# A change to a kernel

A Trainium2 kernel in raw Bass. Each change is traced through the code before it is run; then its result is given, and at the end why.

## The inputs

From the reference program:

~~~python
kernel_name = 'mk_conv_seq_d4_conv_nchw512_r2_d4b286'
~~~

The reference program's inputs, by name, type and shape:

~~~text
x: float32 [1, 256, 32, 32]
L0_conv_w_qkv: float32 [384, 256]
L0_conv_w_proj: float32 [256, 128]
L0_conv_b_proj: float32 [256]
L0_conv_pos_bias: float32 [1, 8, 16, 16]
L0_conv_gamma: float32 [256]
L0_conv_beta: float32 [256]
L1_conv_gn_gamma: float32 [256]
L1_conv_gn_beta: float32 [256]
L1_conv_wq: float32 [256, 256]
L1_conv_bq: float32 [256]
L1_conv_wk: float32 [256, 256]
L1_conv_bk: float32 [256]
L1_conv_wv: float32 [256, 256]
L1_conv_bv: float32 [256]
L1_conv_wo: float32 [256, 256]
L1_conv_bo: float32 [256]
L2_conv_gamma: float32 [256]
L2_conv_beta: float32 [256]
L2_conv_w_qkv: float32 [768, 256]
L2_conv_b_qkv: float32 [768]
L2_conv_w_proj: float32 [256, 256]
L2_conv_b_proj: float32 [256]
L3_conv_Wq: float32 [128, 256]
L3_conv_bq: float32 [128]
L3_conv_Wk: float32 [128, 256]
L3_conv_bk: float32 [128]
L3_conv_Wv: float32 [256, 256]
L3_conv_bv: float32 [256]
L3_conv_Ws: float32 [32, 256]
L3_conv_bs: float32 [32]
L3_conv_We: float32 [32, 256]
L3_conv_be: float32 [32]
~~~

## The kernel

This version passes the check below. Parts that the changes do not touch are left out, as marked.

~~~python
from contextlib import ExitStack
import concourse.bass as bass
from concourse import mybir
F32 = mybir.dt.float32
F32R = mybir.dt.float32r
ALU = mybir.AluOpType
ACT = mybir.ActivationFunctionType
AX = mybir.AxisListType
P = 128
C = 256
KC = C // P
N = 1024
HALF = 512
NH = 8
TILES = N // P
DP = 32
LAYERS = 3
HEAD_DIM = (16, 32, 32)
HEADS_B = 4
BLOCKS = 2 * NH // HEADS_B
UNITS_L = BLOCKS * HEADS_B
STEPS = UNITS_L * TILES
LEAD = 16
A_RING = 4
A_FOUR = (9, 45, 45)
B_RING = 3
PAIRS = TILES // 2
E_SLOTS = 34
SUM_UNITS = 6
SUM_SLOTS = 2 * SUM_UNITS + 4
SLOTS = 5
POS_ROWS = 4
SHIFT_ROW = P - 2
NORM_GROUP = 8
EPS_LN = 1e-5
EPS_GN = (None, 1e5, 1e-5)
# ... lines 37 to 40 left out
RES = 16
W_COLS = (3 * 128 + C, 4 * C, 4 * C)
FOLDED = BLOCKS - 1
REC_STEPS = (66, 94, 117)
PER_ROW = HALF // DP
LEAD_GROWTH = (1, 3, 5, 7)
VALUE_STEPS = ((29, 37, 45, 53), (61, 69, 77, 85), (93, 101, 107, 115))
DEN_STEPS = (49, 81, 111)
OBIAS_STEP = 118
LAST_STEP = 124
OUT_STEPS = (112, 114, 121)
POOL_UNITS = 14
def unit_of(j):
    b, u = j // HEADS_B, j % HEADS_B
    g, f = b // 2, b % 2
    return b, u, g, f, HEADS_B * g + u
def lead_of(s):
    return LEAD + sum(step <= s for step in LEAD_GROWTH)
def maxima_at(s):
    return range(s + lead_of(s - 1) if s > -LEAD else 0, min(s + lead_of(s) + 1, STEPS))
def rows_step(j):
    return TILES * j - (10 if j > 2 else 6)
VALUES_AT = {s: (b, k) for b in range(BLOCKS - 1) for k, s in enumerate(VALUE_STEPS[b])}
ROWS_AT = {rows_step(j): j for j in range(UNITS_L)}
def slot_plan():
    free, done, plan, at = list(range(E_SLOTS)), 0, [], {}
    for s in range(STEPS):
        if not free:
            b, k = done // PAIRS, done % PAIRS
            free += [at[32 * b + 8 * u + t] for u in range(HEADS_B) for t in (2 * k, 2 * k + 1)]
            done += 1
        at[s] = free.pop(0)
        plan.append((at[s], done))
    return plan
def sum_slot(j, k):
    return 2 * (j % SUM_UNITS) + k if k < 2 else 2 * SUM_UNITS + 2 * (j % 2) + k - 2
def attention_chain(nc, x, xt, w0, w1, w2, w3, pos_bias, cols, row0, row3, out):
    ctx = ExitStack()
    with ctx:
        def sb(name, shape, dt=F32):
            return ctx.enter_context(nc.sbuf_tensor(name, shape, dt))
        def sem(name):
            return ctx.enter_context(nc.semaphore(name))
        X = sb("X", [P, KC, N])
        att = sb("att", [P, KC, N])
        XN = att
# ... lines 87 to 90 left out
        q_stack = sb("q_stack", [P, SLOTS, N], F32R)
        k_stack = sb("k_stack", [P, SLOTS, N], F32R)
        V = sb("V", [P, TILES, NH * DP])
        E = sb("E", [P, E_SLOTS, HALF])
        SUMS = sb("SUMS", [P, SUM_SLOTS, HALF])
        ones = sb("ones", [P, P])
# ... lines 97 to 101 left out
        W = [W0, W12, W12]
# ... lines 103 to 107 left out
        ident = sb("ident", [P, P])
        group_avg = sb("group_avg", [P, P])
# ... lines 110 to 130 left out
        posH = SUMS[0:NH, 8:10, :].rearrange("p a n -> p (a n)")
        posL = SUMS[0:NH, 10:12, :].rearrange("p a n -> p (a n)")
        Y = SUMS[:, 8:12, :].rearrange("p a (b c) -> p (a b) c", c=C)
        row0_sb = SUMS[:, 0, 0:C]
        XT = E[:, 0:5, :].rearrange("p a n -> p (a n)")[:, 0:TILES * (C + 1)].rearrange("p (t c) -> p t c", t=TILES)
        OUT = E[:, 8:12, :].rearrange("p (c a) n -> p c (a n)", c=KC)
        QK = V
        QK_prod = SUMS[:, 0:2, :].rearrange("p a (t d) -> p (a t) d", d=P)
        QS = att[:, 0, 0:TILES * L3_DIM].rearrange("p (t d) -> p t d", t=TILES)
# ... lines 140 to 145 left out
        banks = ctx.enter_context(nc.psum_tensor("banks", [P, 8, HALF], F32))
        S, M, PV = banks[:, 0:6, :], banks[:, 6, :], banks[:, 7, :]
        B = banks[:, 0:B_RING, :]
        A = banks[:, B_RING:B_RING + A_RING, :]
        B_PROJ, GAM, BET = [(0, 1), (12, 13), (24, 25)], [(2, 3), (14, 15), (26, 27)], [(4, 5), (16, 17), (28, 29)]
        BQ, BK, BV = [None, (6, 7), (18, 19)], [None, (8, 9), (20, 21)], [None, (10, 11), (22, 23)]
        BE = 30
        x_in, cols_in, w_in, w_v, w_o, pos_dma, row_in, out_dma = (
            [sem(f"x_in{i}") for i in range(2)], sem("cols_in"), [sem(f"w_in{l}") for l in range(4)], sem("w_v"),
            sem("w_o"), sem("pos_dma"), sem("row_in"), sem("out_dma"))
        const_set, ones_set, v_ones, stacks_clear = sem("const_set"), sem("ones_set"), sem("v_ones"), sem("stacks_clear")
        pool_chain, dve_chain = sem("pool_chain"), sem("dve_chain")
        pos_late = [sem(f"pos_late{i}") for i in range(NH - SLOTS)]
        pos_ready, pos_rows, one_rows_in = sem("pos_ready"), sem("pos_rows"), sem("one_rows_in")
        xn_ready = sem("xn_ready")
        proj_done, v_out, high_ready, split_ready = sem("proj_done"), sem("v_out"), sem("high_ready"), sem("split_ready")
        stack_dma = [sem(f"stack_dma{h}") for h in range(NH)]
        half_dma = sem("half_dma")
        second_dma = [sem(f"second_dma{h}") for h in range(HEADS_B)]
        a_done, a_used = sem("a_done"), sem("a_used")
# ... lines 166 to 191 left out
        UNITS = [[("q", 0, 0), ("k", 0, 0), ("k", 0, 1), ("q", 0, 1), ("v", 0, 4), ("v", 4, 4)]]
# ... lines 193 to 197 left out
        V0 = [sum(sum(x[0] == "v" for x in u) for u in UNITS[:l]) for l in range(LAYERS)]
        def qk_count(l, n):
            return QK0[l] + sum(x[0] != "v" for x in UNITS[l][:n + 1])
        def v_count(l, n):
            return V0[l] + sum(x[0] == "v" for x in UNITS[l][:n + 1])
        EARLY = (6, 4, 4)
        LATE_PE = [{}] + 2 * [{-15 + 2 * i: (4 + i // 2, i % 2) for i in range(16)}]
        LATE_ACT = [{}] + 2 * [{5: 8, 9: 9, 13: 10, 17: 11}]
        LATE_DVE = [{}] + 2 * [{7: 8, 11: 9, 15: 10, 19: 11}]
        def proj_bank(n):
            return (B[:, 0, :], B[:, 1, :], PV[:, :], M[:, :])[n] if n < 4 else (PV[:, :], M[:, :])[n % 2]
        def stack_count(l):
            return 16 * 6 * (l + 1)
        def second_count(l):
            return 16 * 3 * (l + 1)
        def half_count(l):
            return 16 * 3 * (l + 1)
        def maxima_tile(i):
            r = i % TILES
            return (r % 4, r // 4) if i < TILES else (r // 2, r % 2)
        def slot_of(h):
            return h % SLOTS
        E_PLAN = slot_plan()
        PAIRS_L = BLOCKS * PAIRS
        POOL_FIRST = (HEADS_B * (BLOCKS - 1), 0, 0)
        DVE_SUMS_L = (UNITS_L - POOL_UNITS) * (TILES - 1)
        def den_groups(l, b, k=1):
            return 2 * BLOCKS * l + 2 * b + k + 1 - 2 * (BLOCKS - 1)
        def dma_count(l, j):
            return 16 * (l * POOL_UNITS // 2 - (l > 0) * POOL_FIRST[0] // 2 + (j - POOL_FIRST[l]) // 2 + 1)
        def sum_count(l, j, k):
            return PAIRS * (l * POOL_UNITS - (l > 0) * POOL_FIRST[0] + j - POOL_FIRST[l]) + k + 1
        def unit_sum_count(l, j, t):
            return DVE_SUMS_L * l + (TILES - 1) * (j - POOL_UNITS) + t
        DENS_IN_RING = (0, BLOCKS - 2, BLOCKS - 2)
        def ring_of_rows(l, j):
            at = rows_step(j)
            return j + max(at, 0) + sum(d < at for d in DEN_STEPS[:DENS_IN_RING[l]])
        def ring_of_scores(l, s):
            return s + sum(rows_step(j) <= s for j in range(UNITS_L)) + sum(d < s for d in DEN_STEPS[:DENS_IN_RING[l]])
        def ring_of_den(l, b):
            return ring_of_scores(l, DEN_STEPS[b]) + 1
        def den_bank(l, b):
            return B[:, ring_of_den(l, b) % B_RING, :] if b < DENS_IN_RING[l] else M
        IN_RING = []
# ... lines 243 to 246 left out
        def maxima_plan(l):
            plan, last = [], {}
            for i in range(STEPS):
                bank = i % 3 if i < A_FOUR[l] else (i - A_FOUR[l] + 3) % A_RING
                plan.append((bank, last.get(bank)))
                last[bank] = i
            return plan
        A_PLAN = [maxima_plan(l) for l in range(LAYERS)]
        PV_OUTS = BLOCKS - 1
        DEN_OUTS = BLOCKS - 1
        def den_count(l, b):
            return DEN_OUTS * (l - 1) + b + 1
        def pv_count(l, b):
            return PV_OUTS * l + b + 1
        p0 = 3 * HEAD_DIM[0]
        OUT_BANK = (3, 5, 4, 0)
        QKS_BANK, XT_BANK = (1, 2), (3, 4)
        KE_BANK = (5, 0)
        FINAL = (1, 2, 3, 4)
        UNIT_ORDER = (0, 2, 1, 3)
        TURNED = (0, 1, 2, 3)
        def token_out(t):
            return S[:, t // 2, C * (t % 2):C * (t % 2 + 1)] if t < TILES // 2 else S[:, t - 2, 0:C]
        def token_pair_out(pair):
            return S[:, pair, :].rearrange("p (t c) -> p t c", c=C) if pair < 2 else S[:, 2 * pair - 2:2 * pair, 0:C]
        QUARTER = HALF // 2
        rec_rows = nc.dram_tensor("rec_rows", (P, PER_ROW), F32, kind="Internal").ap()
        block = ctx.enter_context(nc.Block())
        def head_row(l, h):
            return 16 * h if l == 0 else DP * (h % 4)
        first, second, both = slice(0, HALF), slice(HALF, N), slice(0, N)
        HIGH_Q, LOW_Q = ((0, qH), (1, qH)), ((2, qL),)
        HIGH_K, LOW_K = ((0, kH), (2, kH)), ((1, kL),)
        def load_q(eng, l, h, cs, done, parts=HIGH_Q + LOW_Q):
            p, d, slot = head_row(l, h), HEAD_DIM[l], slot_of(h)
            for blk, src in parts:
                eng.dma_start(q_stack[d * blk:d * (blk + 1), slot, cs].bitcast(F32),
                              src[p:p + d, cs].bitcast(F32)).then_inc(done, 16)
        def load_k(eng, l, h, cs, done, parts=HIGH_K + LOW_K):
            p, d, slot = head_row(l, h), HEAD_DIM[l], slot_of(h)
            for blk, src in parts:
                eng.dma_start(k_stack[d * blk:d * (blk + 1), slot, cs].bitcast(F32),
                              src[p:p + d, cs].bitcast(F32)).then_inc(done, 16)
        @block.sync
        def _(sp):
            sp.dma_start(W0[:, :, 0:2 * P], w0[:, :, 0:2 * P]).then_inc(w_in[0], 16)
            for half in range(2):
                sp.dma_start(X[:, :, HALF * half:HALF * (half + 1)],
                             x[:, :, HALF * half:HALF * (half + 1)].rearrange("c p n -> p c n")).then_inc(x_in[half], 16)
            sp.dma_start(W0[:, :, 2 * P:], w0[:, :, 2 * P:]).then_inc(w_v, 16)
            sp.wait_ge(stacks_clear, 3)
            def shift_rows(l, j):
                m = UNITS_L * l + j
                _, _, _, f, h = unit_of(j)
                sp.wait_ge(rows_out, m + 1)
                sp.dma_start(q_stack[SHIFT_ROW:P, slot_of(h), HALF * f:HALF * (f + 1)].bitcast(F32)
                             .rearrange("r (t c) -> r t c", t=4),
                             mHL[:, m % 2, :].bitcast(F32)).then_inc(shift_dma[m % 2], 16)
            def fold_sums(l, b):
                if l == 0:
                    sp.wait_ge(pv_out, pv_count(l, b))
                    src, row = pv_sb, DP // 2
                else:
                    sp.wait_ge(den_out, den_count(l, b))
                    src, row = den_sb, 0
                sp.dma_start(den_in[:, :], src[row:P:DP, :].rearrange("u (d n) -> u d n", n=PER_ROW)).then_inc(dens_folded, 16)
            def reciprocal_rows(l, b):
                sp.wait_ge(recs_folded, FOLDED * l + b + 1)
                sp.wait_ge(recs_spread, 16 * (FOLDED * l + b))
                sp.dma_start(rec_rows, rec_out[:, :]).then_inc(recs_rows, 16)
            def spread_reciprocals(l, b):
                sp.wait_ge(recs_rows, 16 * (FOLDED * l + b + 1))
                sp.wait_ge(att_ready, FOLDED * l + b)
                sp.wait_ge(att_tail, 2 * l)
                sp.dma_start(rec_sb[:, :],
                             rec_rows.rearrange("(u o d) n -> u o (d n)", u=HEADS_B, o=1)
                             .to_broadcast([HEADS_B, DP, HALF])).then_inc(recs_spread, 16)
            for l in range(LAYERS):
                if l:
                    sp.wait_ge(b_done, STEPS * l)
                sp.wait_ge(high_ready, QK0[l] + 1)
                load_q(sp, l, 0, first, stack_dma[0], HIGH_Q)
                sp.wait_ge(split_ready, QK0[l] + 1)
                load_q(sp, l, 0, first, stack_dma[0], LOW_Q)
                for half, cs, done in ((0, first, stack_dma[0]), (1, second, half_dma)):
                    sp.wait_ge(high_ready, QK0[l] + 2 + half)
                    load_k(sp, l, 0, cs, done, HIGH_K)
                    sp.wait_ge(split_ready, QK0[l] + 2 + half)
                    load_k(sp, l, 0, cs, done, LOW_K)
                for h in (1, 2):
                    load_q(sp, l, h, first, stack_dma[h])
                    load_k(sp, l, h, both, stack_dma[h])
                shift_rows(l, 0)
                load_q(sp, l, 3, first, stack_dma[3])
                load_k(sp, l, 3, both, stack_dma[3])
                sp.wait_ge(split_ready, QK0[l] + 4)
                for h in (0, 1):
# ... lines 344 to 349 left out
                if l == 0:
                    sp.dma_start(W12[:, :, :], w1).then_inc(w_in[1], 16)
                    sp.dma_start(bias3[:, :], row3.to_broadcast([P, L3_COLS])).then_inc(row_in, 16)
                    sp.dma_start(row0_sb, row0.to_broadcast([P, C])).then_inc(xt_in, 16)
                if l == 1:
                    sp.dma_start(W3[:, :, :], w3).then_inc(w_in[3], 16)
# ... lines 356 to 359 left out
                for h in range(4, NH):
                    if h >= SLOTS:
                        shift_rows(l, h + 1)
                        sp.wait_ge(b_done, STEPS * l + 32 + TILES * (h - SLOTS + 1))
                    load_q(sp, l, h, both, stack_dma[h])
                    load_k(sp, l, h, both, stack_dma[h])
# ... lines 366 to 388 left out
                             OUT[:, n // 2, HALF * (n % 2):HALF * (n % 2 + 1)]).then_inc(out_dma, 16)
            sp.wait_ge(out_dma, 64)
        @block.gpsimd
        def _(pool):
            pool.dma_start(pos_in[:, :, :], pos_bias[0]).then_inc(pos_dma, 16)
            pool.memset(ones[:, :], 1.0).then_inc(ones_set, 1)
            pool.memset(k_stack[:, :, :].bitcast(F32), 0.0).then_inc(stacks_clear, 1)
            pool.wait_ge(ones_set, 1)
            pool.wait_ge(stacks_clear, 3)
            for dst, r in ((q_stack, p0), (k_stack, p0 + 2), (k_stack, SHIFT_ROW)):
                pool.dma_start(dst[r:r + 2, :, :].bitcast(F32), ones[0:2 * SLOTS * N // P, :]).then_inc(one_rows_in, 16)
            pool.memset(ident[:, :], 0.0).then_inc(pool_chain, 1)
            pool.memset(V[:, :, :], 1.0).then_inc(v_ones, 1)
            pool.memset(group_avg[:, :], 1.0 / NORM_GROUP).then_inc(pool_chain, 1)
            pool.memset(eps[:, 0:1], EPS_LN).then_inc(const_set, 1)
            pool.memset(eps[:, 1:2], EPS_GN[1]).then_inc(const_set, 1)
            pool.memset(eps[:, 2:3], EPS_GN[2]).then_inc(const_set, 1)
            pool.wait_ge(pool_chain, 2)
            pool.affine_select(out=ident[:, :], in_=ident[:, :], compare_op=ALU.not_equal, fill=1.0, base=0,
                               pattern=[[-1, P]], channel_multiplier=1).then_inc(const_set, 1)
            ga = group_avg[:, :].rearrange("p (g j) -> p g j", j=NORM_GROUP)
            pool.affine_select(out=ga, in_=ga, compare_op=ALU.is_ge, fill=0.0, base=0,
                               pattern=[[-NORM_GROUP, P // NORM_GROUP], [0, NORM_GROUP]],
                               channel_multiplier=1).then_inc(pool_chain, 1)
            pool.wait_ge(pool_chain, 3)
            pool.affine_select(out=ga, in_=ga, compare_op=ALU.is_ge, fill=0.0, base=NORM_GROUP - 1,
                               pattern=[[NORM_GROUP, P // NORM_GROUP], [0, NORM_GROUP]],
                               channel_multiplier=-1).then_inc(const_set, 1)
            for part, src in enumerate((posH, posL)):
                pool.wait_ge(pos_ready, part + 1)
                for dst, r in ((q_stack, p0 + 2 + part), (k_stack, p0 + part)):
                    pool.dma_start(dst[r:r + 1, 0:SLOTS, :].bitcast(F32), src[0:SLOTS, :]).then_inc(pos_rows, 16)
            def load_pos(h):
                pool.wait_ge(b_done, 32 + TILES * (h - SLOTS + 1))
                for part, src in enumerate((posH, posL)):
                    for dst, r in ((q_stack, p0 + 2 + part), (k_stack, p0 + part)):
                        pool.dma_start(dst[r:r + 1, slot_of(h), :].bitcast(F32), src[h:h + 1, :]).then_inc(pos_late[h - SLOTS], 16)
            def normalise(l, b):
                g, f = b // 2, b % 2
                pool.wait_ge(recs_spread, 16 * (FOLDED * l + b + 1))
                pool.wait_ge(pv_out, pv_count(l, b))
                pool.tensor_tensor(att[:, g, HALF * f:HALF * (f + 1)], pv_sb[:, :], rec_sb[:, :],
                                   ALU.mult).then_inc(att_ready, 1)
# ... lines 432 to 463 left out
        def _(act):
            act.dma_start(col[:, :], cols).then_inc(cols_in, 16)
            act.wait_ge(ones_set, 1)
            act.activation(q_stack[:, 2:SLOTS, :],
                           ones[:, 0:1].to_broadcast([P, (SLOTS - 2) * N]).rearrange("p (h n) -> p h n", n=N),
                           ACT.Copy, scale=0.0).then_inc(stacks_clear, 1)
            def project_out(l, n):
                kind, c, half = UNITS[l][n]
                act.wait_ge(proj_done, UNIT0[l] + n + 1)
                src = proj_bank(n)
                if kind == "v":
                    t, tiles = c, half
                    if l == 0:
                        act.activation(V[:, t:t + tiles, :].rearrange("p t (h d) -> p t h d", d=DP)[:, :, :, 0:16],
                                       src.rearrange("p (t h d) -> p t h d", t=tiles, d=16),
                                       ACT.Copy).then_inc(v_out, 1)
                    else:
                        act.activation(V[:, t:t + tiles, :], src.rearrange("p (t d) -> p t d", t=tiles),
                                       ACT.Copy).then_inc(v_out, 1)
                    return
                high = (qH if kind == "q" else kH)[:, HALF * half:HALF * (half + 1)]
                if c:
                    act.wait_ge(half_dma, half_count(l))
                    for h in range(HEADS_B):
                        act.wait_ge(stack_dma[h], stack_count(l))
                        if kind == "q":
                            act.wait_ge(second_dma[h], second_count(l))
                scale = 0.25 if kind == "q" and l == 0 else 1.0
                bias = 0.0
                if l:
                    i = (BQ if kind == "q" else BK)[l][c]
                    bias = col[:, i:i + 1]
                act.activation(high, src, ACT.Identity, bias=bias, scale=scale).then_inc(high_ready, 1)
            def shift_out(l, j):
                m = UNITS_L * l + j
                act.wait_ge(rows_done, m + 1)
                if m >= 2:
                    act.wait_ge(shift_dma[m % 2], 16 * (m // 2))
                act.activation(mHL[:, m % 2, :], B[0:8, ring_of_rows(l, j) % B_RING, 0:P], ACT.Copy).then_inc(rows_out, 1)
            def probabilities(l, s):
                v = STEPS * l + s
                slot, freed = E_PLAN[s]
                if freed:
                    act.wait_ge(pv_done, PAIRS_L * l + freed)
                if freed and l:
                    b, k = (freed - 1) // PAIRS, (freed - 1) % PAIRS
                    act.wait_ge(sum_ready, sum_count(l, HEADS_B * (b + 1) - 1, k))
                act.wait_ge(b_done, v + 1)
                act.activation(E[:, slot, :], B[:, ring_of_scores(l, s) % B_RING, :], ACT.Exp,
                               scale=1.0 if l == 0 else float(HEAD_DIM[l]) ** -0.5).then_inc(e_ready, 1)
            def numerators_out(l, b):
                act.wait_ge(pv_done, PAIRS_L * l + PAIRS * (b + 1))
                act.wait_ge(att_ready, FOLDED * l + b)
                act.activation(pv_sb[:, :], PV[:, :], ACT.Copy).then_inc(pv_out, 1)
            def denominators_out(l, b):
                act.wait_ge(den_done, den_groups(l, b))
                act.wait_ge(dens_folded, 16 * (FOLDED * l + b))
                act.activation(den_sb[:, :], den_bank(l, b), ACT.Copy).then_inc(den_out, 1)
            NUMERATORS_AT = [{57: 0, 89: 1, 118 if l else 113: 2} for l in range(LAYERS)]
            DENOMINATORS_AT = [{}] + 2 * [{DEN_STEPS[0]: 0, DEN_STEPS[1]: 1, 113: 2}]
            for l in range(LAYERS):
                if l == 0:
                    act.wait_ge(cols_in, 16)
                if l == 1:
                    for half in range(2):
                        tiles = slice(TILES // 2 * half, TILES // 2 * (half + 1))
                        act.wait_ge(token_ready, TILES // 2 * (half + 1))
                        act.activation(rstd8[:, 0, tiles], token_mv[:, tiles, 1], ACT.Sqrt, bias=eps[:, 0:1]).then_inc(sd_ready, 1)
                    for i, u in enumerate(UNIT_ORDER):
                        c, cs = u // 2, slice(HALF * (u % 2), HALF * (u % 2 + 1))
                        act.wait_ge(y_turned, i + 1)
                        act.activation(X[:, c, cs], S[:, TURNED[i], :], ACT.Identity, scale=col[:, GAM[0][c]:GAM[0][c] + 1],
                                       bias=col[:, BET[0][c]:BET[0][c] + 1]).then_inc(ln_out, 1)
                if l:
# ... lines 538 to 541 left out
                for n in range(6):
                    if l == 0 and n == 4:
                        act.wait_ge(v_ones, 1)
                    project_out(l, n)
                shift_out(l, 0)
# ... lines 547 to 554 left out
                    if s in NUMERATORS_AT[l]:
                        numerators_out(l, NUMERATORS_AT[l][s])
                    if s in DENOMINATORS_AT[l]:
                        denominators_out(l, DENOMINATORS_AT[l][s])
                if l < 2:
                    if l == 0:
                        act.wait_ge(const_set, 5)
                    else:
                        act.wait_ge(eps_read, 2)
                    act.activation(spare[:, 0:1], eps[:, 0:1], ACT.Sqrt).then_inc(eps_read, 1)
            act.wait_ge(pv_done, PAIRS_L * LAYERS)
            act.wait_ge(sum_ready, sum_count(LAYERS - 1, POOL_UNITS - 1, PAIRS - 1))
            act.wait_ge(unit_sums, DVE_SUMS_L * LAYERS)
            act.activation(XT[:, :, C:C + 1], ones[:, 0:TILES].rearrange("p (t o) -> p t o", o=1), ACT.Copy).then_inc(xt_used, 1)
            for t in range(TILES):
                act.wait_ge(xt_done, t + 1)
                act.activation(XT[:, t, 0:C], S[:, XT_BANK[t % 2], 0:C], ACT.Copy).then_inc(xt_used, 1)
            act.wait_ge(gate_sums, TILES)
            act.activation(gate[:, 1, :], gate[:, 0, :], ACT.Exp, scale=-1.0 / 128).then_inc(gate_exp, 1)
            def key_out(half):
                cs = slice(HALF * half, HALF * (half + 1))
                act.wait_ge(ke_done, half + 1)
                act.activation(Ke[:, cs], S[L3_DIM:2 * L3_DIM, KE_BANK[half], :], ACT.Identity,
                               bias=col[L3_DIM:2 * L3_DIM, BE:BE + 1]).then_inc(ke_used, 1)
                act.activation(ke_stack[:, cs], S[0:L3_STACK, KE_BANK[half], :], ACT.Identity,
                               bias=col[0:L3_STACK, BE:BE + 1]).then_inc(ke_used, 1)
# ... lines 581 to 586 left out
            for u in (1, 3):
                act.wait_ge(vo_done, u + 1)
                act.activation(OUT[:, u // 2, HALF:N], S[:, FINAL[u], :], ACT.Copy).then_inc(fin_act, 1)
        @block.vector
        def _(dve):
            chain = [0]
            def link(ins):
                chain[0] += 1
                ins.then_inc(dve_chain, 1)
                dve.wait_ge(dve_chain, chain[0])
            dve.memset(q_stack[:, 0:2, :].bitcast(F32), 0.0).then_inc(stacks_clear, 1)
            dve.wait_ge(pos_dma, 16)
            pv_rows = pos_v[:, :, :].rearrange("p (y two) x -> p y two x", two=2)
            link(dve.tensor_scalar(pos_t[:, 0:RES, :], pos_in[:, :, :], 0.25, None, ALU.mult))
            link(dve.tensor_scalar(pos_t[:, RES:2 * RES, :], pos_in[:, :, :], 0.75, None, ALU.mult))
            quarter, most = pos_t[:, 0:RES, :], pos_t[:, RES:2 * RES, :]
            link(dve.tensor_tensor(pv_rows[:, 1:RES, 0, :], most[:, 1:RES, :], quarter[:, 0:RES - 1, :], ALU.add))
            link(dve.tensor_tensor(pv_rows[:, 0:RES - 1, 1, :], most[:, 0:RES - 1, :], quarter[:, 1:RES, :], ALU.add))
# ... lines 605 to 613 left out
            link(dve.tensor_copy(pos_x[:, :, RES - 1, 1], pos_v[:, :, RES - 1]))
            dve.tensor_copy(posH.bitcast(F32R), pos).then_inc(pos_ready, 1)
            dve.wait_ge(pos_ready, 1)
            dve.tensor_tensor(posL.bitcast(F32R), pos, posH, ALU.subtract).then_inc(pos_ready, 1)
            dve.wait_ge(cols_in, 16)
            def split(l, n):
                kind, c, half = UNITS[l][n]
                high, low = (qH, qL) if kind == "q" else (kH, kL)
                cs = slice(HALF * half, HALF * (half + 1))
                if l == 0:
                    scalar, op = (0.25 if kind == "q" else 1.0), ALU.mult
                else:
                    i = (BQ if kind == "q" else BK)[l][c]
                    scalar, op = col[:, i:i + 1], ALU.add
                dve.wait_ge(high_ready, qk_count(l, n))
                dve.scalar_tensor_tensor(out=low[:, cs], in0=proj_bank(n), scalar=scalar, in1=high[:, cs].bitcast(F32),
                                         op0=op, op1=ALU.subtract).then_inc(split_ready, 1)
# ... lines 631 to 650 left out
            def folded_reciprocals(l, b):
                n = FOLDED * l + b
                dve.wait_ge(dens_folded, 16 * (n + 1))
                dve.wait_ge(recs_rows, 16 * n)
                dve.reciprocal(rec_out[:, :], den_in[:, :]).then_inc(recs_folded, 1)
            def add_exps(l, j, t):
                slot, first = sum_slot(j, 0), E[:, E_PLAN[TILES * j][0], :]
                dve.wait_ge(e_ready, STEPS * l + TILES * j + t + 1)
                if t > 1:
                    dve.wait_ge(unit_sums, unit_sum_count(l, j, t - 1))
                elif l:
                    dve.wait_ge(den_done, den_groups(l, BLOCKS - 2))
                dve.tensor_tensor(SUMS[:, slot, :], SUMS[:, slot, :] if t > 1 else first, E[:, E_PLAN[TILES * j + t][0], :],
                                  ALU.add).then_inc(unit_sums, 1)
            def obias_of(l):
                dve.wait_ge(vb_done, l)
                dve.tensor_tensor(obias[:, :], M[:, 0:2], col[:, B_PROJ[l][0]:B_PROJ[l][1] + 1],
                                  ALU.add).then_inc(obias_set, 1)
            def last_block(l):
                dve.wait_ge(den_done, den_groups(l, BLOCKS - 1))
                for part in range(2):
                    cs = slice(QUARTER * part, QUARTER * (part + 1))
                    dve.reciprocal(last_rec[:, cs], M[:, cs]).then_inc(rec_ready, 1)
                dve.wait_ge(pv_done, PAIRS_L * (l + 1))
                for part in range(2):
                    cs = slice(QUARTER * part, QUARTER * (part + 1))
                    dve.wait_ge(rec_ready, 2 * l + part + 1)
                    dve.tensor_tensor(att[:, KC - 1, HALF + QUARTER * part:HALF + QUARTER * (part + 1)], PV[:, cs],
                                      last_rec[:, cs], ALU.mult).then_inc(att_tail, 1)
            def group_norm(l):
                g = gsmall
# ... lines 682 to 698 left out
            def unit_stats(u):
                dve.bn_stats(stats[:, u // 2, u % 2, :],
                             X[:, u // 2, HALF * (u % 2):HALF * (u % 2 + 1)]).then_inc(stats_in, 1)
            def residual_sum(l, i):
                u = UNIT_ORDER[i]
                c, cs = u // 2, slice(HALF * (u % 2), HALF * (u % 2 + 1))
                dve.wait_ge(out_done, 4 * l + i + 1)
                dve.scalar_tensor_tensor(out=X[:, c, cs], in0=S[:, OUT_BANK[u], :], scalar=obias[:, c:c + 1],
                                         in1=X[:, c, cs], op0=ALU.add, op1=ALU.add).then_inc(x_ready, 1)
            def token_sums(pair):
                dve.wait_ge(out_done, pair + 1)
                dve.tensor_tensor(Y[:, 2 * pair:2 * pair + 2, :], token_pair_out(pair),
                                  Y[:, 2 * pair:2 * pair + 2, :], ALU.add).then_inc(y_ready, 1)
                dve.wait_ge(y_ready, pair + 1)
                for t in (2 * pair, 2 * pair + 1):
                    dve.bn_stats(token_stats[:, t, :], Y[:, t, :]).then_inc(token_in, 1)
                for t in (2 * pair, 2 * pair + 1):
                    dve.wait_ge(token_in, t + 1)
                    dve.bn_aggr(token_mv[:, t, :], token_stats[:, t, :]).then_inc(token_ready, 1)
            def token_scale(half):
                tiles = slice(TILES // 2 * half, TILES // 2 * (half + 1))
                dve.wait_ge(sd_ready, half + 1)
                dve.reciprocal(rstd8[:, 1, tiles], rstd8[:, 0, tiles]).then_inc(rstd_ready, 1)
                dve.wait_ge(token_ready, TILES // 2 * (half + 1))
                dve.wait_ge(rstd_ready, half + 1)
                for t in range(TILES // 2 * half, TILES // 2 * (half + 1)):
                    dve.tensor_scalar(Y[:, t, :], Y[:, t, :], token_mv[:, t, 0:1], rstd8[:, 1, t:t + 1],
                                      ALU.subtract, ALU.mult).then_inc(y_scaled, 1)
# ... lines 727 to 766 left out
            dve.wait_ge(row_in, 16)
            dve.tensor_reduce(fold[:, :], ident[:, :].rearrange("p (g d) -> p d g", d=L3_DIM), AX.X, ALU.add).then_inc(fold_set, 1)
            for t in range(TILES):
                b = t % 2
# ... lines 771 to 786 left out
            def key_low(half):
                cs = slice(HALF * half, HALF * (half + 1))
                mid = slice(L3_DIM, 2 * L3_DIM)
                dve.wait_ge(ke_used, 2 * (half + 1))
                dve.tensor_tensor(ke_stack[mid, cs], Ke[:, cs], ke_stack[mid, cs].bitcast(F32),
                                  ALU.subtract).then_inc(ke_ready, 1)
# ... lines 793 to 815 left out
        def _(pe):
            def keep_warm(n):
                for _ in range(n):
                    pe.matmul(PV[:, 0:P], ones[:, :], ones[:, :], start=True, stop=True)
            def projection(l, n, chunks=range(2)):
                kind, c, half = UNITS[l][n]
                src = X if l == 0 else XN
                bank = proj_bank(n)
                if n >= 4 and 0 in chunks:
                    if UNITS[l][n - 2][0] == "v":
                        pe.wait_ge(v_out, v_count(l, n - 2))
                    else:
                        pe.wait_ge(split_ready, qk_count(l, n - 2))
                if kind == "v":
                    t, tiles = c, half
                    wide = HALF // tiles
                    for j in range(tiles):
                        if 2 * j // tiles not in chunks:
                            continue
                        for kc in range(KC):
                            mm = pe.matmul(bank[:, wide * j:wide * (j + 1)],
                                           src[:, kc, P * (t + j):P * (t + j + 1)],
                                           W[l][:, kc, 2 * wide:3 * wide], start=(kc == 0), stop=(kc == KC - 1))
                else:
                    wide = P if l == 0 else C
                    off = (0 if kind == "q" else wide) + P * c
                    for kc in chunks:
                        mm = pe.matmul(bank, W[l][:, kc, off:off + P],
                                       src[:, kc, HALF * half:HALF * (half + 1)],
                                       start=(kc == 0), stop=(kc == KC - 1))
                if 1 in chunks:
                    mm.then_inc(proj_done, 1)
            def scores_for_max(l, i):
# ... lines 849 to 851 left out
                if r == 0:
                    pe.wait_ge(stack_dma[h], stack_count(l))
                    if f and g == 0:
                        pe.wait_ge(second_dma[h], second_count(l))
                    if l == 0 and h >= SLOTS:
                        pe.wait_ge(pos_late[h - SLOTS], 16 * POS_ROWS)
                if i == HEADS_B:
                    pe.wait_ge(half_dma, half_count(l))
                bank, reader = A_PLAN[l][i]
                if reader is not None:
                    pe.wait_ge(a_used, STEPS * l + reader + 1)
                if i == A_FOUR[l]:
                    if l == 0:
                        pe.wait_ge(v_out, v_count(l, 5))
                    else:
                        pe.wait_ge(split_ready, qk_count(l, 11))
                t, half = maxima_tile(i)
                q0, k0 = HALF * f + P * t, HALF * half
                pe.matmul(A[:, bank, :], q_stack[0:SHIFT_ROW, slot, q0:q0 + P],
                          k_stack[0:SHIFT_ROW, slot, k0:k0 + HALF], start=True, stop=True).then_inc(a_done, 1)
            def ring_free(l, i):
                if i < B_RING:
                    return
                kind, at = IN_RING[l][i - B_RING]
                if kind == "den":
                    pe.wait_ge(den_out, den_count(l, at))
                elif kind == "rows":
                    pe.wait_ge(rows_out, UNITS_L * l + at + 1)
                else:
                    pe.wait_ge(e_ready, STEPS * l + at + 1)
            def transpose_max(l, j):
                m = UNITS_L * l + j
                pe.wait_ge(max_split, 3 * (m + 1))
                ring_free(l, ring_of_rows(l, j))
                pe.transpose(B[0:8, ring_of_rows(l, j) % B_RING, 0:P], maxHL[:, m % 2, 1:3, :].rearrange("p a t -> p (a t)").bitcast(F32),
                             ident[:, :]).then_inc(rows_done, 1)
            def scores(l, s):
                j, t = s // TILES, s % TILES
                _, _, _, f, h = unit_of(j)
                m, slot = UNITS_L * l + j, slot_of(h)
                if t == 0:
                    pe.wait_ge(shift_dma[m % 2], 16 * (m // 2 + 1))
                ring_free(l, ring_of_scores(l, s))
                pe.matmul(B[:, ring_of_scores(l, s) % B_RING, :], k_stack[:, slot, P * t:P * (t + 1)],
                          q_stack[:, slot, HALF * f:HALF * (f + 1)],
                          start=True, stop=True).then_inc(b_done, 1)
            def values(l, b, t):
                pe.wait_ge(e_ready, STEPS * l + 32 * b + 24 + t + 1)
                if t == 0 and b:
                    pe.wait_ge(pv_out, pv_count(l, b - 1))
                for u in range(HEADS_B):
                    h = HEADS_B * (b // 2) + u
                    mm = pe.matmul(PV[DP * u:DP * (u + 1), :], V[:, t, DP * h:DP * (h + 1)],
                                   E[:, E_PLAN[32 * b + 8 * u + t][0], :], start=(t == 0), stop=(t == TILES - 1))
                if t % 2:
                    mm.then_inc(pv_done, 1)
            def denominators(l, b, k):
                bank, first = den_bank(l, b), HEADS_B * b
                if k == 0 and b < DENS_IN_RING[l]:
                    ring_free(l, ring_of_den(l, b))
                elif k == 0:
                    pe.wait_ge(a_used, STEPS * (l + 1))
                pe.wait_ge(sum_dma[0], dma_count(l, first + 2))
                pe.wait_ge(sum_dma[1], dma_count(l, first + 3))
                for u in range(HEADS_B):
                    mm = pe.matmul(bank[DP * u:DP * (u + 1), :], ones[:, 0:DP], SUMS[:, sum_slot(first + u, k), :],
                                   start=(k == 0), stop=(k == 1))
                mm.then_inc(den_done, 1)
            def last_denominators(l, k):
                first = HEADS_B * (BLOCKS - 1)
                if k == 0:
                    pe.wait_ge(a_used, STEPS * (l + 1))
                    pe.wait_ge(sum_dma[0], dma_count(l, first))
                    pe.wait_ge(sum_dma[1], dma_count(l, first + 1))
                    if l:
                        pe.wait_ge(obias_set, l)
# ... lines 928 to 935 left out
            def project(l, half, kc, c):
                wo = W_COLS[l] - C
                mm = pe.matmul(S[:, OUT_BANK[2 * c + half], :], W[l][:, kc, wo + P * c:wo + P * (c + 1)],
                               att[:, kc, HALF * half:HALF * (half + 1)], start=(kc == 0), stop=(kc == KC - 1))
                if kc == KC - 1:
                    mm.then_inc(out_done, 1)
            def project_ahead(l, i):
                pe.wait_ge(a_used, STEPS * (l + 1))
                pe.wait_ge(att_ready, FOLDED * l + i // 2 + 1)
                if l == 2:
                    pe.wait_ge(w_o, 16)
                project(l, i // 2, 0, i % 2)
            def value_bias(l):
                wo = W_COLS[l] - C
                pe.wait_ge(den_out, den_count(l, BLOCKS - 2))
                if l == 2:
                    pe.wait_ge(w_o, 16)
                for c in range(KC):
                    for k in range(KC):
                        mm = pe.matmul(M[:, c:c + 1], W[l][:, k, wo + P * c:wo + P * (c + 1)],
                                       col[:, BV[l][k]:BV[l][k] + 1], start=(k == 0), stop=(k == KC - 1))
                mm.then_inc(vb_done, 1)
            pe.wait_ge(ones_set, 1)
            keep_warm(18)
            for l in range(LAYERS):
                pe.wait_ge(w_in[l], 16)
                if l == 0:
                    pe.wait_ge(x_in[0], 16)
                else:
                    keep_warm(5 if l == 1 else 14)
                    pe.wait_ge(stat_ready, 3 * l - 1)
                    pe.matmul(M[:, 2:4], group_avg[:, :], mv[:, :, 0], start=True, stop=True).then_inc(stat_done, 1)
                    keep_warm(3)
                    pe.wait_ge(stat_ready, 3 * l)
                    pe.matmul(M[:, 4:6], group_avg[:, :], gsmall[:, 3, :], start=True, stop=True).then_inc(stat_done, 1)
                    keep_warm(6)
                    pe.wait_ge(xn_ready, 4 * (l - 1) + 2)
                for n in range(EARLY[l]):
                    if n == 2:
                        if l:
                            pe.wait_ge(xn_ready, 4 * l)
                        else:
                            pe.wait_ge(x_in[1], 16)
                    if n == 4 and l == 0:
                        pe.wait_ge(w_v, 16)
                    projection(l, n)
                if l == 0:
                    pe.wait_ge(const_set, 5)
                    pe.wait_ge(one_rows_in, 48)
                    pe.wait_ge(pos_rows, 16 * 4)
                for s in range(-LEAD, STEPS):
                    if s in ROWS_AT:
                        transpose_max(l, ROWS_AT[s])
                    for i in maxima_at(s):
# ... lines 990 to 1053 left out
            def keys(half, kc):
                mm = pe.matmul(S[0:L3_STACK, KE_BANK[half], :], W3[:, kc, L3_COLS:L3_COLS + L3_STACK],
                               X[:, kc, HALF * half:HALF * (half + 1)], start=(kc == 0), stop=(kc == KC - 1))
                if kc == KC - 1:
                    mm.then_inc(ke_done, 1)
            def residual(u):
                pe.matmul(S[:, FINAL[u], :], ident[:, :], X[:, u // 2, HALF * (u % 2):HALF * (u % 2 + 1)],
                          start=True, stop=False)
# ... lines 1062 to 1119 left out
def kernel(**inputs):
# ... lines 1121 to 1124 left out
    def chunks(w):
        return np.ascontiguousarray(w.reshape(KC, P, -1).transpose(1, 0, 2))
# ... lines 1127 to 1140 left out
    cols[0:L3_STACK, 30] = np.tile(g["L3_conv_be"], 3)
# ... lines 1142 to 1148 left out
    args = [nc.dram_tensor(n, a.shape, mybir.dt.from_np(a.dtype), kind="ExternalInput").ap() for n, a in arrays.items()]
    out = nc.dram_tensor("out_dram", (KC, P, N), F32, kind="ExternalOutput").ap()
# ... lines 1151 to 1154 left out
~~~

## The check

Each version is built for the chip and then run in the instruction-level simulator with its race detector on. The run must end, and the outputs must be finite and agree with the reference within bounds. A version can fail by a data race, a semaphore race, a deadlock, NaN or inf, wrong values, a read of memory that it has not written, or a refusal by the build. The simulator fills memory that was never written with NaN and refuses most reads of bytes that still belong to an earlier tile.

## Change 1, to the kernel above

~~~diff
--- before.py
+++ after.py
@@ -153,6 +153,7 @@
         x_in, cols_in, w_in, w_v, w_o, pos_dma, row_in, out_dma = (
             [sem(f"x_in{i}") for i in range(2)], sem("cols_in"), [sem(f"w_in{l}") for l in range(4)], sem("w_v"),
             sem("w_o"), sem("pos_dma"), sem("row_in"), sem("out_dma"))
+        ident_set = sem("ident_set")
         const_set, ones_set, v_ones, stacks_clear = sem("const_set"), sem("ones_set"), sem("v_ones"), sem("stacks_clear")
         pool_chain, dve_chain = sem("pool_chain"), sem("dve_chain")
         pos_late = [sem(f"pos_late{i}") for i in range(NH - SLOTS)]
@@ -294,7 +295,7 @@
                 sp.dma_start(X[:, :, HALF * half:HALF * (half + 1)],
                              x[:, :, HALF * half:HALF * (half + 1)].rearrange("c p n -> p c n")).then_inc(x_in[half], 16)
             sp.dma_start(W0[:, :, 2 * P:], w0[:, :, 2 * P:]).then_inc(w_v, 16)
-            sp.wait_ge(stacks_clear, 3)
+            sp.wait_ge(stacks_clear, 4)
             def shift_rows(l, j):
                 m = UNITS_L * l + j
                 _, _, _, f, h = unit_of(j)
@@ -330,7 +331,7 @@
                 load_q(sp, l, 0, first, stack_dma[0], LOW_Q)
                 for half, cs, done in ((0, first, stack_dma[0]), (1, second, half_dma)):
                     sp.wait_ge(high_ready, QK0[l] + 2 + half)
-                    load_k(sp, l, 0, cs, done, HIGH_K)
+                    load_k(sp, l, 0, cs, done, HIGH_K[:1])
                     sp.wait_ge(split_ready, QK0[l] + 2 + half)
                     load_k(sp, l, 0, cs, done, LOW_K)
                 for h in (1, 2):
@@ -392,20 +393,24 @@
         def _(pool):
             pool.dma_start(pos_in[:, :, :], pos_bias[0]).then_inc(pos_dma, 16)
             pool.memset(ones[:, :], 1.0).then_inc(ones_set, 1)
-            pool.memset(k_stack[:, :, :].bitcast(F32), 0.0).then_inc(stacks_clear, 1)
-            pool.wait_ge(ones_set, 1)
-            pool.wait_ge(stacks_clear, 3)
-            for dst, r in ((q_stack, p0), (k_stack, p0 + 2), (k_stack, SHIFT_ROW)):
-                pool.dma_start(dst[r:r + 2, :, :].bitcast(F32), ones[0:2 * SLOTS * N // P, :]).then_inc(one_rows_in, 16)
+            pool.memset(k_stack[:, 0:3, :].bitcast(F32), 0.0).then_inc(stacks_clear, 1)
             pool.memset(ident[:, :], 0.0).then_inc(pool_chain, 1)
-            pool.memset(V[:, :, :], 1.0).then_inc(v_ones, 1)
-            pool.memset(group_avg[:, :], 1.0 / NORM_GROUP).then_inc(pool_chain, 1)
             pool.memset(eps[:, 0:1], EPS_LN).then_inc(const_set, 1)
             pool.memset(eps[:, 1:2], EPS_GN[1]).then_inc(const_set, 1)
             pool.memset(eps[:, 2:3], EPS_GN[2]).then_inc(const_set, 1)
+            pool.wait_ge(pool_chain, 1)
+            pool.affine_select(out=ident[:, :], in_=ident[:, :], compare_op=ALU.not_equal, fill=1.0, base=0,
+                               pattern=[[-1, P]], channel_multiplier=1).then_inc(ident_set, 1)
+            pool.wait_ge(ones_set, 1)
+            pool.wait_ge(stacks_clear, 4)
+            for dst, r in ((q_stack, p0), (k_stack, p0 + 2), (k_stack, SHIFT_ROW)):
+                pool.dma_start(dst[r:r + 2, :, :].bitcast(F32), ones[0:2 * SLOTS * N // P, :]).then_inc(one_rows_in, 16)
+            for part, src in enumerate((posH, posL)):
+                pool.wait_ge(pos_ready, part + 1)
+                for dst, r in ((q_stack, p0 + 2 + part), (k_stack, p0 + part)):
+                    pool.dma_start(dst[r:r + 1, 0:SLOTS, :].bitcast(F32), src[0:SLOTS, :]).then_inc(pos_rows, 16)
+            pool.memset(group_avg[:, :], 1.0 / NORM_GROUP).then_inc(pool_chain, 1)
             pool.wait_ge(pool_chain, 2)
-            pool.affine_select(out=ident[:, :], in_=ident[:, :], compare_op=ALU.not_equal, fill=1.0, base=0,
-                               pattern=[[-1, P]], channel_multiplier=1).then_inc(const_set, 1)
             ga = group_avg[:, :].rearrange("p (g j) -> p g j", j=NORM_GROUP)
             pool.affine_select(out=ga, in_=ga, compare_op=ALU.is_ge, fill=0.0, base=0,
                                pattern=[[-NORM_GROUP, P // NORM_GROUP], [0, NORM_GROUP]],
@@ -414,10 +419,6 @@
             pool.affine_select(out=ga, in_=ga, compare_op=ALU.is_ge, fill=0.0, base=NORM_GROUP - 1,
                                pattern=[[NORM_GROUP, P // NORM_GROUP], [0, NORM_GROUP]],
                                channel_multiplier=-1).then_inc(const_set, 1)
-            for part, src in enumerate((posH, posL)):
-                pool.wait_ge(pos_ready, part + 1)
-                for dst, r in ((q_stack, p0 + 2 + part), (k_stack, p0 + part)):
-                    pool.dma_start(dst[r:r + 1, 0:SLOTS, :].bitcast(F32), src[0:SLOTS, :]).then_inc(pos_rows, 16)
             def load_pos(h):
                 pool.wait_ge(b_done, 32 + TILES * (h - SLOTS + 1))
                 for part, src in enumerate((posH, posL)):
@@ -467,6 +468,9 @@
             act.activation(q_stack[:, 2:SLOTS, :],
                            ones[:, 0:1].to_broadcast([P, (SLOTS - 2) * N]).rearrange("p (h n) -> p h n", n=N),
                            ACT.Copy, scale=0.0).then_inc(stacks_clear, 1)
+            act.activation(k_stack[:, 3:SLOTS, :],
+                           ones[:, 0:1].to_broadcast([P, (SLOTS - 3) * N]).rearrange("p (h n) -> p h n", n=N),
+                           ACT.Copy, scale=0.0).then_inc(stacks_clear, 1)
             def project_out(l, n):
                 kind, c, half = UNITS[l][n]
                 act.wait_ge(proj_done, UNIT0[l] + n + 1)
@@ -494,6 +498,9 @@
                     i = (BQ if kind == "q" else BK)[l][c]
                     bias = col[:, i:i + 1]
                 act.activation(high, src, ACT.Identity, bias=bias, scale=scale).then_inc(high_ready, 1)
+                if kind == "k" and not c:
+                    act.wait_ge(high_ready, qk_count(l, n))
+                    load_k(act, l, 0, second if half else first, half_dma if half else stack_dma[0], HIGH_K[1:])
             def shift_out(l, j):
                 m = UNITS_L * l + j
                 act.wait_ge(rows_done, m + 1)
@@ -524,6 +531,7 @@
             for l in range(LAYERS):
                 if l == 0:
                     act.wait_ge(cols_in, 16)
+                    act.wait_ge(stacks_clear, 4)
                 if l == 1:
                     for half in range(2):
                         tiles = slice(TILES // 2 * half, TILES // 2 * (half + 1))
@@ -558,7 +566,7 @@
                         denominators_out(l, DENOMINATORS_AT[l][s])
                 if l < 2:
                     if l == 0:
-                        act.wait_ge(const_set, 5)
+                        act.wait_ge(const_set, 4)
                     else:
                         act.wait_ge(eps_read, 2)
                     act.activation(spare[:, 0:1], eps[:, 0:1], ACT.Sqrt).then_inc(eps_read, 1)
@@ -595,6 +603,7 @@
                 ins.then_inc(dve_chain, 1)
                 dve.wait_ge(dve_chain, chain[0])
             dve.memset(q_stack[:, 0:2, :].bitcast(F32), 0.0).then_inc(stacks_clear, 1)
+            dve.memset(V[:, :, :], 1.0).then_inc(v_ones, 1)
             dve.wait_ge(pos_dma, 16)
             pv_rows = pos_v[:, :, :].rearrange("p (y two) x -> p y two x", two=2)
             link(dve.tensor_scalar(pos_t[:, 0:RES, :], pos_in[:, :, :], 0.25, None, ALU.mult))
@@ -964,6 +973,7 @@
                 else:
                     keep_warm(5 if l == 1 else 14)
                     pe.wait_ge(stat_ready, 3 * l - 1)
+                    pe.wait_ge(const_set, 4)
                     pe.matmul(M[:, 2:4], group_avg[:, :], mv[:, :, 0], start=True, stop=True).then_inc(stat_done, 1)
                     keep_warm(3)
                     pe.wait_ge(stat_ready, 3 * l)
@@ -980,7 +990,7 @@
                         pe.wait_ge(w_v, 16)
                     projection(l, n)
                 if l == 0:
-                    pe.wait_ge(const_set, 5)
+                    pe.wait_ge(ident_set, 1)
                     pe.wait_ge(one_rows_in, 48)
                     pe.wait_ge(pos_rows, 16 * 4)
                 for s in range(-LEAD, STEPS):
~~~

### Trace

1. The hunks in order.
   - New semaphore `ident_set`.
   - SP's wait on `stacks_clear` goes from 3 to 4.
   - SP's `load_k(..., HIGH_K)` for head 0 becomes `HIGH_K[:1]`, so only block 0.
   - Pool: the memset of `k_stack` shrinks to slots 0:3; `ident` is built first with `ident_set`; the ones DMAs wait for `stacks_clear` 4; the pos-row DMAs move ahead of `group_avg`; the V memset leaves.
   - ACT: a zeroing activation on `k_stack[:, 3:SLOTS]`, incrementing `stacks_clear`.
   - ACT: after a `high` write for k with c=0, it issues the block 2 DMA itself.
   - ACT: `wait_ge(stacks_clear, 4)` at l=0, and `const_set` 5 becomes 4.
   - DVE: memset of V to 1.0 with `v_ones`.
   - PE: `const_set` 4 before the `group_avg` matmul; `ident_set` 1 in place of `const_set` 5.

2. Counts of `stacks_clear`. Writers: Pool k slots 0:3 (+1), ACT q 2:5 (+1), ACT k 3:5 (+1), DVE q 0:2 (+1), total 4. Waiters: SP 4, Pool 4, ACT 4. All are at the full total, so no partial value meets them. Slots 0..2, 3..4 cover k; 0..1, 2..4 cover q.

3. Operands of the new ACT zeroing. Output `k_stack[:, 3:SLOTS, :]` is F32R, [128, 2, 1024]; input is `ones[:, 0:1]` broadcast to [P, 2048], rearranged to h=2, n=1024. It matches the form of the q one with 3 slots. Its read of `ones` follows `act.wait_ge(ones_set, 1)` on the same engine. Zero times scale gives 0, not NaN, since `ones` is 1.0.

4. `const_set` totals. Increments now: three eps memsets (3), final `group_avg` select (1): 4. The ident increment left for `ident_set`. ACT waits 4, PE waits 4. Any remaining waiter at 5 would hang; the printed ones at 5 were ACT and PE, both changed. In unseen lines one might exist, but the printed lines show none. Does the wait for 4 cover all? Yes, it is the full total.

5. `pool_chain`. Before: ident memset, group_avg memset (2), first select (3). Now: ident memset makes 1; `wait_ge(pool_chain, 1)`; ident select; later group_avg memset makes 2; wait 2; select makes 3; wait 3. At wait 1 only the ident memset has been issued, so the wait is exact.

6. Readers of `ident`. First PE reader is `transpose_max`, after PE waits `ident_set` 1 within l=0. Is there an earlier read in the l=0 projections? `projection` reads W, X only. DVE reads `ident` in the final `tensor_reduce`, long after; its ordering ran through `row_in` and earlier chains. Formerly it was ordered by PE's `const_set` 5, then PE semaphores that DVE waited for; now PE's `ident_set` takes that role. Closed.

7. Readers of `group_avg`. PE at l=1 and 2, `pe.wait_ge(const_set, 4)` precedes the matmul `M[:, 2:4]`. The second matmul is later on the same engine. Readers of `eps`: ACT in `rstd8` at l=1 and `spare` at l=0's end, after `const_set` 4. The group_norm eps use comes later on ACT, if there. Could anything read eps earlier? None is printed.

8. V. The memset moves to DVE with `v_ones`; ACT waits `v_ones` 1 at l=0, n=4 before writing V. `QK = V` aliases only at the end. DVE's next instructions wait on `pos_dma` and then `link` counts `dve_chain`; the memset has its own semaphore, so the chain count is untouched. Does `pos_in`, `pos_v`, `pos_t` or `pos_x` alias V? Those definitions lie in left-out lines, 110 to 130 and 605 to 613. If they aliased V, the old Pool memset of V would have raced with DVE's pos work, since nothing printed orders them: Pool's memset waited only for `ones_set` 1 and `stacks_clear` 3, while DVE's pos steps waited for `pos_dma`. The passing kernel with its race detector therefore argues against that alias. V closes for the printed lines.

9. Pos rows moved on Pool. They wait for `pos_ready` 1 and 2, raised by DVE. Does DVE wait on anything Pool raises later? Before that point DVE waits on `pos_dma`, issued first by Pool, and its own chain. No cycle. The pos DMA writes rows p0+2.. and p0.. of cleared stacks: Pool has waited `stacks_clear` 4 before. The ones rows are distinct: q rows 48:50, k rows 50:52, k 126:128; pos q rows 50, 51, k rows 48, 49. No overlap. Pool's memset of `group_avg` does not touch these.

10. ACT's own DMA. In `project_out` for `kind == "k" and not c`: UNITS[0] n=1 is ("k",0,0) and n=2 is ("k",0,1). `act.wait_ge(high_ready, qk_count(l, n))`: l=0, n=1 gives QK0+2; n=2 gives QK0+3. High increments come only from ACT in order, so exact. `load_k(act, l, 0, cs, done, HIGH_K[1:])` writes k_stack rows d*2 to d*3 of slot 0, from kH row 0. At l=0: rows 32:48, clear of pos row 48. Block 0 by SP writes rows 0:16, LOW block 1 16:32. Disjoint.

11. Ordering with the clears: Pool's memset of `k_stack` slots 0:3 must end before the ACT DMA. ACT waits `stacks_clear` 4 in l=0 before any project_out. Closed, and the DMA rows do not reach the ones rows.

12. Ordering at l≥1: SP waits `b_done, STEPS * l` before it overwrites the stacks. ACT has no such explicit wait, yet its DMA overwrites k_stack slot 0, read by the last layer's scores and maxima. ACT's `probabilities(l-1, s)` does `act.wait_ge(b_done, v + 1)`; for s=127 that is STEPS*l. So ACT observed all score matmuls. The maxima reads by PE were issued before the last score: `maxima_at(s)` runs ahead, and PE matmuls complete in program order, as the Trainium skill says of TensorE. Closed. At d=32 block 2 is rows 64:96.

13. WAW against the preceding DMA into slot 0, that of head 5 (slot_of(5)=0), rows of layer l-1. PE waited `stack_dma[5]` before its maxima, and ACT follows PE through `b_done`. Covered. Ones/pos rows: `load_pos(5)` to slot 0 touches rows 48, 49 in k, which lie under block 1 at d=32, not block 2 (rows 64:96). Covered by the `pos_late` wait too.

14. Semaphore counts. `stack_dma[0]` per layer: SP q HIGH 2 + LOW 1, k half 0 HIGH 1 + LOW 1, ACT 1: total 6, so 16*6*(l+1) holds. `half_dma`: SP 2 + ACT 1 = 3, so 16*3 holds. Two queues now raise one semaphore; waiters want the layer's full total. Could next-layer increments satisfy an earlier wait? ACT's l=1 DMA follows `b_done` 128, after PE passed its layer-0 waits. ACT's c=1 waits on `half_dma`/`stack_dma[0]` also precede. Fine.

15. Source lifetime: kH is overwritten by c=1 high in ACT after `half_count` and `stack_count` waits, which include ACT's own DMAs, already issued at n=1, 2. No self-deadlock: SP's half progresses on `split_ready` 2, 3 from DVE. DVE's low writes kL, another buffer. In layer l+1, ACT's kH write follows all loads, observed by PE.

16. Deadlock on startup: ACT waits `stacks_clear` 4 needing Pool's memset, DVE's memset, ACT's own pair, none of which waits for ACT's projection. PE waits `v_out`, fine. ACT's HWDGE issue is legal and without cast, both sides bitcast to F32.

17. Left-out lines (group_norm, maxima, scores_for_max parts) may hold further `const_set` or `v_ones` uses; they are not guessed. The riskiest access is ACT's block 2 DMA into `k_stack` slot 0 at l=1, closed by `act.wait_ge(b_done, v + 1)` at s=127. The forecast is a pass.

Verdict before the run: it passes the check (chance of passing: 84 in 100).

### Result

The version passed the check.

## Why change 1 passed

A near version failed with a data race:

~~~text
RaceCondition: Single-core race (core 0)
WRITE(k_stack) without proper synchronization with prior op WRITE(k_stack) which is Pool instruction #7, but this WRITE is only synchronized with Pool instructions through #6. The current op is SDMA packets on HWDGE queue of Activation (qActDynamicHW) engines 0,1,2,3,4,5,6,7,8,9,10,11,12,13,14,15 (#1 on engine 0).
Prior Instruction I-475 :  PL Memset out=[dt.float32@k_stack_set:[[5120, 128], [1, 3072]]] mode=Const constant=0  update:S[stacks_clear]++1
[cut]
~~~

From that version to this one:

~~~diff
--- before.py
+++ after.py
@@ -532,4 +532,5 @@
                 if l == 0:
                     act.wait_ge(cols_in, 16)
+                    act.wait_ge(stacks_clear, 4)
                 if l == 1:
                     for half in range(2):
~~~

The riskiest new access is the load moved from SP to ACT, `load_k(act, l, 0, second if half else first, ..., HIGH_K[1:])`. At layer 0 it writes rows 32:48 of `k_stack` slot 0, which Pool also clears with `pool.memset(k_stack[:, 0:3, :].bitcast(F32), 0.0)`.

In the kernel before the change SP issued that load, behind `sp.wait_ge(stacks_clear, 3)`. On ACT that protection must be restated, and `act.wait_ge(stacks_clear, 4)` does so. Four instructions raise the semaphore once each: Pool's memset, DVE's memset and two ACT activations. Only the full count therefore shows that Pool's memset has finished.

The near version differs only by lacking this line. Its message names a write by the Activation HWDGE queue against Pool instruction #7, Memset I-475. The pattern `[[5120, 128], [1, 3072]]` is three slots of 1024 in rows of 5 × 1024, so it is that memset. ACT was synchronized with Pool only through #6, likely the `ones` memset behind `act.wait_ge(ones_set, 1)`. The waits on `proj_done` and `high_ready` order nothing against the clear.

The deciding rule comes from the message: two writes to the same bytes, one by a DMA and one by a compute instruction of another engine, need a synchronization chain. The code shows which line supplies it.

On a chip. No chip run of this version is shown, and a pass in the simulator leaves that open.

The trace in hindsight. The forecast was right. Step 11 decided it: it names Pool's memset of slots 0:3, the ACT load and the wait for `stacks_clear` 4, the pair and the line that the near run confirms. 

Recounted: four `stacks_clear` increments, four of `const_set`, six DMAs on `stack_dma[0]` and three on `half_dma` per layer, and 128 steps per layer.

Step 17 ranked the layer 1 reuse as riskiest; no run shown removes that order. Step 12 rests on the left-out loop that calls `probabilities`, steps 14 and 15 on unprinted `UNITS` for later layers, and step 8 on inference about left-out buffers. The pass settles those doubts, and the unseen uses of `const_set`, for the simulator only.

To carry over. When a DMA moves to another engine's queue, list the waits that stood before it on the old engine and check that the new engine has each one that the DMA's source or destination needs, directly or through a synchronization chain, before the issue that needs it, and, if several engines raise the semaphore, at a count that shows the needed increments have landed.
